# A change to a kernel

A Trainium2 kernel in raw Bass. Each change is traced through the code before it is run; then its result is given, and at the end why.

## The inputs

From the reference program:

~~~python
kernel_name = 'mk_perceiver_d1_seqx_r4_b1d950'
~~~

The reference program's inputs, by name, type and shape:

~~~text
x: float32 [64, 32, 256]
ctx_1024: float32 [64, 257, 256]
L0_xattn_Wq: float32 [256, 256]
L0_xattn_bq: float32 [256]
L0_xattn_Wk: float32 [256, 256]
L0_xattn_bk: float32 [256]
L0_xattn_Wv: float32 [256, 256]
L0_xattn_bv: float32 [256]
L0_xattn_Wo: float32 [256, 256]
L0_xattn_bo: float32 [256]
L0_attn_norm_w: float32 [256]
L0_attn_in_proj_w: float32 [256, 5152]
L0_attn_conv_w: float32 [3072, 4]
L0_attn_conv_b: float32 [3072]
L0_attn_dt_bias: float32 [32]
L0_attn_A_log: float32 [32]
L0_attn_D: float32 [32]
L0_attn_gate_norm_w: float32 [2048]
L0_attn_out_proj_w: float32 [2048, 256]
L0_ffn_W1: float32 [1024, 256]
L0_ffn_b1: float32 [1024]
L0_ffn_W2: float32 [256, 1024]
L0_ffn_b2: float32 [256]
~~~

## The kernel

This version passes the check below. Parts that the changes do not touch are left out, as marked.

~~~python
from contextlib import ExitStack
import numpy as np
import concourse.bass as bass
from concourse import mybir
F32 = mybir.dt.float32
BF16 = mybir.dt.bfloat16
ALU = mybir.AluOpType
ACT = mybir.ActivationFunctionType
AX = mybir.AxisListType
ds = bass.ds
P = 128
B, L, D = 64, 32, 256
S = 257
NH, HD = 16, 16
T = B * L
NT = T // P
BT = P // L
DC = D // P
KC = 2
SW = S + 1
HG = 4
NG = NH // HG
LN_EPS = 1e-5
MH, MP = 32, 64
MG, MN = 8, 64
HPG = MH // MG
TAPS = 4
D_IN = MH * MP
CONV = D_IN + 2 * MG * MN
D_PROJ = D_IN + CONV + MH
CH = D_IN // P
CB = MG * MN // P
CC = CONV // P
RMS_EPS = 1e-5
LOG_CUT, LOG_TOP = 40.0, 80.0
LOG_INF = 88.722839
LOG_FLOOR = -200.0
QSCALE = float(HD) ** -0.5
def wait(eng, sem, value):
    if not (isinstance(value, int) and value <= 0):
        eng.wait_ge(sem, value)
class Shared:
    def __init__(self, nc, ctx):
        def sb(name, shape, dt=F32):
            return ctx.enter_context(nc.sbuf_tensor(name, shape, dt))
# ... lines 46 to 52 left out
        self.in_w = ctx.enter_context(nc.semaphore("in_mixer_w"))
def const_masks(pool, sh, qmask, omask, made):
    n = 0
    def done(ins):
        nonlocal n
        n += 1
        ins.then_inc(made, 1)
        pool.wait_ge(made, n)
    def select(t, pattern, base, mult, op=ALU.is_ge, fill=0.0):
        done(pool.affine_select(out=t, in_=t, compare_op=op, fill=fill, base=base,
                                pattern=pattern, channel_multiplier=mult))
    done(pool.memset(sh.ident[:, :], 0.0))
    select(sh.ident[:, :], [[-1, P]], 0, 1, ALU.not_equal, 1.0)
    later = sh.later[:, :].rearrange("p (b s) -> p b s", b=BT)
    done(pool.memset(sh.later[:, :], 1.0))
    select(later, [[-L, BT], [-1, L]], -1, 1)
    select(later, [[L, BT], [0, L]], L - 1, -1)
    causal = sh.causal[:, :].rearrange("p (b t) -> p b t", b=BT)
    done(pool.memset(sh.causal[:, :], 1.0))
    select(causal, [[L, BT], [1, L]], 0, -1)
    select(causal, [[-L, BT], [0, L]], 0, 1)
    done(pool.memset(qmask[:, :], 1.0))
    select(qmask[:, :], [[-HD, 8]], 0, 1)
# ... lines 76 to 81 left out
N_MASKS = 14
def query_phase(nc, a, sh, at):
    with ExitStack() as ctx:
        def sb(name, shape, dt=F32):
            return ctx.enter_context(nc.sbuf_tensor(name, shape, dt))
        def sem(name):
            return ctx.enter_context(nc.semaphore(name))
# ... lines 89 to 102 left out
        pT = ctx.enter_context(nc.psum_tensor("q_pT", [P, 2, 512], F32))
        pQ = ctx.enter_context(nc.psum_tensor("q_pQ", [P, 2, 512], F32))
        pV = ctx.enter_context(nc.psum_tensor("q_pV", [P, 512], F32))
# ... lines 106 to 109 left out
        tailT_ps, tailT_ok, vtail_ps, vtail_ok, out_v, bqs_ok, x_ok = (
            sem(n) for n in ("tailT_ps", "tailT_ok", "vtail_ps", "vtail_ok", "out_v", "bqs_ok", "x_ok"))
        x_rows = a["x"].rearrange("(t b) l d -> t (b l) d", b=BT)
        with nc.Block() as block:
            @block.sync
            def _(sp):
                def load_x(t, b):
                    sp.dma_start(xin[:, b, :], x_rows[ds(t, 1), :, :].rearrange("a p d -> p (a d)")
                                 ).then_inc(in_x[b], 16)
                load_x(0, 0)
                load_x(1, 1)
                sp.dma_start(wq[:], a["wq"].rearrange("(c p) n -> p c n", p=P)).then_inc(in_w, 16)
                sp.dma_start(bq[:], a["bq"].rearrange("(c p) -> p c", p=P), allow_slow_non_contiguous=True).then_inc(in_w, 16)
                sp.dma_start(bo[:], a["bo"].partition_broadcast(P)).then_inc(in_w, 16)
                sp.dma_start(tail_rows[:], a["ctx"][:, S - 1, :]).then_inc(in_tail, 16)
                sp.dma_start(at.wk[:], a["wk"].rearrange("(c p) n -> p c n", p=P)).then_inc(in_v, 16)
                sp.dma_start(at.wv[:], a["wv"].rearrange("(c p) n -> p c n", p=P)).then_inc(in_v, 16)
                sp.dma_start(at.wo[:], a["wo"].rearrange("(c p) n -> p c n", p=P)).then_inc(in_v, 16)
                sp.dma_start(at.bk[:], a["bk"].rearrange("(c p) -> p c", p=P), allow_slow_non_contiguous=True).then_inc(in_v, 16)
                sp.dma_start(at.bv[:], a["bv"].partition_broadcast(P)).then_inc(in_v, 16)
                with sp.Fori(1, NT // 2) as i:
                    for b in range(2):
                        sp.wait_ge(x_ok, 2 * i + b - 1)
                        load_x(2 * i + b, b)
                sp.wait_ge(vtail_ok, 1)
                sp.dma_start(at.vtail_dram, vtail[:]).then_inc(out_v, 16)
                sp.wait_ge(out_v, 16)
            @block.gpsimd
            def _(pool):
                const_masks(pool, sh, at.qmask, at.omask, made)
            @block.scalar
            def _(act):
                act.wait_ge(in_w, 48)
                act.activation(bqs[:], bq[:], ACT.Copy, scale=QSCALE).then_inc(bqs_ok, 1)
                act.wait_ge(bqs_ok, 1)
                act.wait_ge(tailT_ps, 1)
                act.activation(at.tailT[:], pV[:, 0:DC * B].rearrange("p (c b) -> p c b", c=DC),
                               ACT.Copy).then_inc(tailT_ok, 1)
                def step(t, b):
                    act.wait_ge(var_ok, t + 1)
                    act.activation(std[:, b:b + 1], var[:, b:b + 1], ACT.Sqrt).then_inc(std_ok, 1)
                    act.wait_ge(xnT_ps, t + 1)
                    act.activation(xnT[:, b], pT[:, b, 0:D].rearrange("p (c n) -> p c n", c=DC),
                                   ACT.Copy).then_inc(xnT_ok, 1)
                    act.wait_ge(q_ps, t + 1)
                    for c in range(DC):
                        act.activation(at.qT[:, c, ds(t * P, P)], pQ[:, b, c * P:(c + 1) * P], ACT.Identity,
                                       bias=bqs[:, c:c + 1], scale=QSCALE).then_inc(q_ok, 1)
                with act.Fori(0, NT // 2) as i:
                    for b in range(2):
                        step(2 * i + b, b)
            @block.vector
            def _(dve):
                dve.wait_ge(made, N_MASKS)
                dve.tensor_reduce(sh.upto[:, :], sh.causal[:, :].rearrange("p (b t) -> p t b", b=BT),
                                  AX.X, ALU.add).then_inc(made_dve, 1)
                dve.memset(at.v[:, :, KC * D:], 0.0).then_inc(made_dve, 1)
                dve.wait_ge(in_w, 48)
                def tile(t, b):
                    k = 4 * t
                    dve.wait_ge(in_x[b], (t - b) * 8 + 16)
                    dve.bn_stats(stats[:, b, :], xin[:, b, :]).then_inc(small, 1)
                    dve.wait_ge(small, k + 1)
                    dve.tensor_tensor(sh.x[:, ds(t, 1), :].rearrange("p a d -> p (a d)"), xin[:, b, :], bo[:],
                                      ALU.add).then_inc(small, 1)
                    dve.bn_aggr(mv[:, b, :], stats[:, b, :]).then_inc(small, 1)
                    dve.wait_ge(small, k + 3)
                    dve.tensor_scalar(var[:, b:b + 1], mv[:, b, 1:2], LN_EPS, None, ALU.add).then_inc(var_ok, 1)
                    dve.wait_ge(std_ok, t + 1)
                    dve.reciprocal(rstd[:, b:b + 1], std[:, b:b + 1]).then_inc(small, 1)
                    dve.wait_ge(small, k + 4)
                    dve.tensor_scalar(xn[:, b, :], xin[:, b, :], mv[:, b, 0:1], rstd[:, b:b + 1],
                                      ALU.subtract, ALU.mult).then_inc(x_ok, 1)
                with dve.Fori(0, NT // 2) as i:
                    for b in range(2):
                        tile(2 * i + b, b)
                dve.wait_ge(vtail_ps, 1)
                dve.wait_ge(in_v, 80)
                dve.tensor_tensor(vtail[:], pV[0:B, 128:128 + D], at.bv[0:B, :], ALU.add).then_inc(vtail_ok, 1)
            @block.tensor
            def _(pe):
                pe.wait_ge(made, N_MASKS)
                pe.wait_ge(in_tail, 16)
                for c in range(DC):
                    ins = pe.transpose(pV[:, c * B:(c + 1) * B], tail_rows[:, c * P:(c + 1) * P],
                                       sh.ident[0:B, 0:B])
                ins.then_inc(tailT_ps, 1)
                pe.wait_ge(tailT_ok, 1)
                pe.wait_ge(in_v, 80)
                for c in range(DC):
                    ins = pe.matmul(pV[0:B, 128:128 + D], at.tailT[:, c, :], at.wv[:, c, :],
                                    start=(c == 0), stop=(c == DC - 1))
                ins.then_inc(vtail_ps, 1)
                pe.wait_ge(in_w, 48)
                def tile(t, b):
                    pe.wait_ge(x_ok, t + 1)
                    for c in range(DC):
                        ins = pe.transpose(pT[:, b, c * P:(c + 1) * P], xn[:, b, c * P:(c + 1) * P], sh.ident[:])
                    ins.then_inc(xnT_ps, 1)
                    pe.wait_ge(xnT_ok, t + 1)
                    for c in range(DC):
                        for e in range(DC):
                            ins = pe.matmul(pQ[:, b, c * P:(c + 1) * P], wq[:, e, c * P:(c + 1) * P],
                                            xnT[:, b, e, :], start=(e == 0), stop=(e == DC - 1))
                    ins.then_inc(q_ps, 1)
                with pe.Fori(0, NT // 2) as i:
                    for b in range(2):
                        tile(2 * i + b, b)
class Attention:
    def __init__(self, nc, ctx):
        def sb(name, shape, dt=F32):
            return ctx.enter_context(nc.sbuf_tensor(name, shape, dt))
        self.qT = sb("qT", [P, DC, T])
        self.wk = sb("wk", [P, DC, D])
        self.wv = sb("wv", [P, DC, D])
        self.wo = sb("wo", [P, DC, D])
        self.bk = sb("bk", [P, DC])
        self.bv = sb("bv", [P, D])
        self.tailT = sb("tailT", [P, DC, B])
        self.qmask = sb("qmask", [P, 8])
        self.omask = sb("omask", [P, D])
        self.v = sb("v", [P, 2, KC * D + 64])
        self.vtail_dram = nc.dram_tensor("vtail_dram", (B, D), F32).ap()
def attention_phase(nc, a, sh, at):
    with ExitStack() as ctx:
        def sb(name, shape, dt=F32):
            return ctx.enter_context(nc.sbuf_tensor(name, shape, dt))
        def ps(name):
            return ctx.enter_context(nc.psum_tensor(name, [P, 512], F32))
        def sem(name):
            return ctx.enter_context(nc.semaphore(name))
        NBUF = 4
        rows = sb("ctx_rows", [P, NBUF, KC * D])
        vtb = sb("vtb", [P, NBUF, D])
        ctxT = sb("ctxT", [P, 2, DC, SW])
        kT = sb("kT", [P, 2, DC, SW])
        qbd = sb("qbd", [P, 2, DC, 8 * L])
        prob = sb("prob", [P, 2, NG, SW])
        nmax = sb("nmax", [P, 2, NG])
        rsum = sb("rsum", [P, 2, NG])
        rinv = sb("rinv", [P, 2, NG])
        probT = sb("probT", [P, 2, 2, KC, P])
        tailpv = sb("tailpv", [P, 2, D])
        omr = sb("omr", [P, 2, D])
        oadd = sb("oadd", [P, 2, D])
        onrm = sb("onrm", [P, 2, D])
        oT = sb("oT", [P, DC, P])
        pX = [ps(f"a_pX{i}") for i in range(3)]
        pS = [ps(f"a_pS{i}") for i in range(2)]
        pP = ps("a_pP")
        pO = ps("a_pO")
        pY = ps("a_pY")
        in_rows = [sem(f"in_rows{i}") for i in range(NBUF)]
        in_vtb = [sem(f"in_vtb{i}") for i in range(NBUF)]
        (ctxT_ps, k_ps, v_ps, s_ps, pT_ps, o_ps, oT_ps, y_ps) = (sem("a_" + n) for n in (
            "ctxT_ps", "k_ps", "v_ps", "s_ps", "pT_ps", "o_ps", "oT_ps", "y_ps"))
        (ctxT_ok, k_ok, p_ok) = (sem("a_" + n) for n in ("ctxT_ok", "k_ok", "p_ok"))
        (tail_ok, v_ok, max_ok, pT_ok, rinv_ok, oadd_ok, onrm_ok, oT_ok, x1_ok) = (
            sem("a_" + n) for n in ("tail_ok", "v_ok", "max_ok", "pT_ok", "rinv_ok", "oadd_ok", "onrm_ok",
                                    "oT_ok", "x1_ok"))
        (qbd_ok, tailpv_ok, omr_ok) = (sem("a_" + n) for n in ("qbd_ok", "tailpv_ok", "omr_ok"))
        ctx_rows = a["ctx"][:, 0:KC * P, :].rearrange("b (p j) d -> b p (j d)", j=KC)
        def steps(eng, step, last):
            step(0, 0, 0)
            for j in range(1, BT + 1):
                step(j, j, 0)
            with eng.Fori(1, NT - 1) as t:
                for j in range(1, BT + 1):
                    step(t * BT + j, j, t)
            for j in range(1, BT):
                step((NT - 1) * BT + j, j, NT - 1)
            last()
        with nc.Block() as block:
            @block.sync
            def _(sp):
                def load(k, i):
                    sp.dma_start(rows[:, i, :], ctx_rows[ds(k, 1), :, :].rearrange("a p n -> p (a n)")
                                 ).then_inc(in_rows[i], 16)
                    sp.dma_start(vtb[:, i, :], at.vtail_dram[ds(k, 1), :].rearrange("a n -> (a n)")
                                 .partition_broadcast(P)).then_inc(in_vtb[i], 16)
                for i in range(NBUF):
                    load(i, i)
                sp.dma_start(sh.w_in[:], a["in_w"].rearrange("(c p) n -> p c n", p=P)).then_inc(sh.in_w, 16)
                sp.dma_start(sh.w_out[:], a["out_w"].rearrange("(j p) n -> p j n", p=P)).then_inc(sh.in_w, 16)
                with sp.Fori(1, B // NBUF) as t:
                    for i in range(NBUF):
                        sp.wait_ge(ctxT_ps, t * NBUF + i - NBUF + 1)
                        sp.wait_ge(tailpv_ok, t * NBUF + i - NBUF + 1)
                        load(t * NBUF + i, i)
            @block.gpsimd
            def _(pool):
                def spread_q(k, i):
                    for c in range(DC):
                        ins = pool.tensor_tensor(
                            qbd[:, i, c, :].rearrange("p (h l) -> p h l", h=8),
                            at.qT[:, c, ds(k * L, L)].unsqueeze(1).broadcast_to((P, 8, L)),
                            at.qmask[:, :].unsqueeze(2).broadcast_to((P, 8, L)), ALU.mult)
                    ins.then_inc(qbd_ok, 1)
                def tail_and_mask(k, i, r):
                    pool.wait_ge(in_vtb[r], (k - r) * 4 + 16)
                    pool.wait_ge(rinv_ok, k + 1)
                    pool.tensor_tensor(tailpv[:, i, :].rearrange("p (g d) -> p g d", g=NG),
                                       vtb[:, r, :].rearrange("p (g d) -> p g d", g=NG),
                                       prob[:, i, :, S - 1:S].broadcast_to((P, NG, D // NG)),
                                       ALU.mult).then_inc(tailpv_ok, 1)
                    pool.tensor_tensor(omr[:, i, :].rearrange("p (g d) -> p g d", g=NG),
                                       at.omask[:, :].rearrange("p (g d) -> p g d", g=NG),
                                       rinv[:, i, :].unsqueeze(2).broadcast_to((P, NG, D // NG)),
                                       ALU.mult).then_inc(omr_ok, 1)
                def step(k, j, t):
                    if not isinstance(k, int) or k > 0:
                        tail_and_mask(k - 1, (j - 1) % 2, (j - 1) % NBUF)
                    if not (isinstance(k, int) and k == B - 1):
                        pool.wait_ge(s_ps, 4 * k)
                        spread_q(k + 1, (j + 1) % 2)
                spread_q(0, 0)
                steps(pool, step, lambda: tail_and_mask(B - 1, 1, NBUF - 1))
            @block.scalar
            def _(act):
                def keys(k, i, c):
                    act.wait_ge(k_ps, 2 * k + c + 1)
                    act.activation(kT[:, i, c, 0:S], pX[1 + c][:, 0:S], ACT.Identity,
                                   bias=at.bk[:, c:c + 1]).then_inc(k_ok, 1)
                def ctx_t(k, i):
                    act.wait_ge(ctxT_ps, k + 1)
                    act.activation(ctxT[:, i, :, 0:KC * P],
                                   pX[0][:, :].rearrange("p (c s) -> p c s", c=DC), ACT.Copy
                                   ).then_inc(ctxT_ok, 1)
                def step(k, j, t):
                    more = not (isinstance(k, int) and k == B - 1)
                    if more:
                        ctx_t(k + 1, (j + 1) % 2)
                    if not isinstance(k, int) or k > 0:
                        wait(act, tailpv_ok, k - 1)
                    for g in range(NG):
                        act.wait_ge(max_ok, 4 * k + g + 1)
                        act.activation(prob[:, j % 2, g, 0:S], pS[g % 2][:, 0:S], ACT.Exp,
                                       bias=nmax[:, j % 2, g:g + 1],
                                       accum_out=rsum[:, j % 2, g:g + 1]).then_inc(p_ok, 1)
                        if more and g % 2 == 1:
                            keys(k + 1, (j + 1) % 2, g // 2)
                ctx_t(0, 0)
                keys(0, 0, 0)
                keys(0, 0, 1)
                steps(act, step, lambda: None)
            @block.vector
            def _(dve):
                def tail(k, i):
                    dve.tensor_copy(ctxT[:, i, :, S - 1:S], at.tailT[:, :, ds(k, 1)]).then_inc(tail_ok, 1)
                def values(k, i):
                    dve.wait_ge(v_ps, k + 1)
                    dve.tensor_tensor(at.v[:, i, 0:KC * D].rearrange("p (j n) -> p j n", j=KC),
                                      pX[0][:, :].rearrange("p (j n) -> p j n", j=KC),
                                      at.bv[:, :].unsqueeze(1).broadcast_to((P, KC, D)), ALU.add
                                      ).then_inc(v_ok, 1)
                def row_max(k, i, g):
                    dve.wait_ge(s_ps, 4 * k + g + 1)
                    dve.tensor_reduce(nmax[:, i, g:g + 1], pS[g % 2][:, 0:S], AX.X, ALU.max,
                                      negate=True).then_inc(max_ok, 1)
                def prob_t(k, h):
                    dve.wait_ge(pT_ps, 2 * k + h + 1)
                    dve.tensor_copy(probT[:, h].rearrange("p g j n -> p (g j n)"), pP[:, :]).then_inc(pT_ok, 1)
                def recip(k, i):
                    dve.wait_ge(p_ok, 4 * k + 4)
                    dve.reciprocal(rinv[:, i, :], rsum[:, i, :]).then_inc(rinv_ok, 1)
                def norm(k, i):
                    dve.wait_ge(o_ps, k + 1)
                    dve.wait_ge(tailpv_ok, k + 1)
                    dve.tensor_tensor(oadd[:, i, :].rearrange("p (g d) -> p g d", g=NG),
                                      pO[:, :].rearrange("p (g d) -> p g d", g=NG)[:, :, 0:D // NG],
                                      tailpv[:, i, :].rearrange("p (g d) -> p g d", g=NG),
                                      ALU.add).then_inc(oadd_ok, 1)
                    dve.wait_ge(omr_ok, k + 1)
                    dve.wait_ge(oadd_ok, k + 1)
                    dve.tensor_tensor(onrm[:, i, :], oadd[:, i, :], omr[:, i, :], ALU.mult).then_inc(onrm_ok, 1)
                def out_t(k, j, t):
                    dve.wait_ge(oT_ps, k + 1)
                    if j == 0:
                        wait(dve, y_ps, t)
                    dve.tensor_reduce(oT[:, :, j * L:(j + 1) * L],
                                      pY[:, 0:D].rearrange("p (c h l) -> p c l h", c=DC, h=HG),
                                      AX.X, ALU.add).then_inc(oT_ok, 1)
                    if j == BT - 1:
                        dve.wait_ge(y_ps, t + 1)
                        x = sh.x[:, ds(t, 1), :].rearrange("p a d -> p (a d)")
                        dve.tensor_tensor(x, x, pY[:, D:2 * D], ALU.add).then_inc(x1_ok, 1)
                def step(k, j, t):
                    first = isinstance(k, int) and k == 0
                    more = not (isinstance(k, int) and k == B - 1)
                    if more:
                        tail(k + 1, (j + 1) % 2)
                    if not first:
                        recip(k - 1, (j - 1) % 2)
                    for h in range(2):
                        row_max(k, j % 2, 2 * h)
                        row_max(k, j % 2, 2 * h + 1)
                        if not first:
                            prob_t(k - 1, h)
                    if not first:
                        norm(k - 1, (j - 1) % 2)
                    if more:
                        values(k + 1, (j + 1) % 2)
                    if not first:
                        out_t(k - 1, j - 1, t)
                tail(0, 0)
                values(0, 0)
                def last():
                    recip(B - 1, 1)
                    prob_t(B - 1, 0)
                    prob_t(B - 1, 1)
                    norm(B - 1, 1)
                    out_t(B - 1, BT - 1, NT - 1)
                steps(dve, step, last)
            @block.tensor
            def _(pe):
                def ctx_t(k, i, r):
                    pe.wait_ge(in_rows[r], (k - r) * 4 + 16)
                    wait(pe, v_ok, k)
                    for c in range(DC):
                        for s in range(KC):
                            ins = pe.transpose(pX[0][:, (c * KC + s) * P:(c * KC + s + 1) * P],
                                               rows[:, r, s * D + c * P:s * D + (c + 1) * P], sh.ident[:])
                    ins.then_inc(ctxT_ps, 1)
                def keys(k, i, c):
                    if c == 0:
                        pe.wait_ge(ctxT_ok, k + 1)
                        pe.wait_ge(tail_ok, k + 1)
                        wait(pe, k_ok, 2 * k)
                    for e in range(DC):
                        ins = pe.matmul(pX[1 + c][:, 0:S], at.wk[:, e, c * P:(c + 1) * P],
                                        ctxT[:, i, e, 0:S], start=(e == 0), stop=(e == DC - 1))
                    ins.then_inc(k_ps, 1)
                def values(k, i):
                    for s in range(KC):
                        for e in range(DC):
                            ins = pe.matmul(pX[0][:, s * D:(s + 1) * D], ctxT[:, i, e, s * P:(s + 1) * P],
                                            at.wv[:, e, :], start=(e == 0), stop=(e == DC - 1))
                    ins.then_inc(v_ps, 1)
                def scores(k, i, g):
                    if g == 0:
                        pe.wait_ge(qbd_ok, k + 1)
                    pe.wait_ge(k_ok, 2 * k + g // 2 + 1)
                    wait(pe, p_ok, 4 * k + g - 1)
                    pe.matmul(pS[g % 2][:, 0:S], qbd[:, i, g // 2, (g % 2) * P:(g % 2 + 1) * P],
                              kT[:, i, g // 2, 0:S], start=True, stop=True).then_inc(s_ps, 1)
                def prob_t(k, i, h):
                    pe.wait_ge(p_ok, 4 * k + 2 * h + 2)
                    wait(pe, pT_ok, 2 * k + h)
                    for g in range(2):
                        for s in range(KC):
                            ins = pe.transpose(pP[:, (g * KC + s) * P:(g * KC + s + 1) * P],
                                               prob[:, i, 2 * h + g, s * P:(s + 1) * P], sh.ident[:])
                    ins.then_inc(pT_ps, 1)
                def pv(k, i, g):
                    if g == 0:
                        wait(pe, oadd_ok, k)
                        pe.wait_ge(v_ok, k + 1)
                    pe.wait_ge(pT_ok, 2 * k + g // 2 + 1)
                    for s in range(KC):
                        ins = pe.matmul(pO[:, g * P:(g + 1) * P], probT[:, g // 2, g % 2, s, :],
                                        at.v[:, i, s * D + g * 64:s * D + g * 64 + P],
                                        start=(s == 0), stop=(s == KC - 1))
                    if g == NG - 1:
                        ins.then_inc(o_ps, 1)
                def out_t(k, i, j, t):
                    pe.wait_ge(onrm_ok, k + 1)
                    wait(pe, oT_ok, k)
                    if j == 0:
                        wait(pe, x1_ok, t)
                    for c in range(DC):
                        ins = pe.transpose(pY[:, c * P:(c + 1) * P], onrm[:, i, c * P:(c + 1) * P], sh.ident[:])
                    ins.then_inc(oT_ps, 1)
                    if j == BT - 1:
                        pe.wait_ge(oT_ok, k + 1)
                        for c in range(DC):
                            ins = pe.matmul(pY[:, D:2 * D], oT[:, c, :], at.wo[:, c, :],
                                            start=(c == 0), stop=(c == DC - 1))
                        ins.then_inc(y_ps, 1)
                def step(k, j, t):
                    first = isinstance(k, int) and k == 0
                    more = not (isinstance(k, int) and k == B - 1)
                    i, p = j % 2, (j - 1) % 2
                    for h in range(2):
                        scores(k, i, 2 * h)
                        if more and h == 0:
                            ctx_t(k + 1, (j + 1) % 2, (j + 1) % NBUF)
                        scores(k, i, 2 * h + 1)
                        if not first:
                            prob_t(k - 1, p, h)
                        if more:
                            keys(k + 1, (j + 1) % 2, h)
                        if not first:
                            pv(k - 1, p, 2 * h)
                            pv(k - 1, p, 2 * h + 1)
                    if more:
                        values(k + 1, (j + 1) % 2)
                    if not first:
                        out_t(k - 1, p, j - 1, t)
                ctx_t(0, 0, 0)
                keys(0, 0, 0)
                keys(0, 0, 1)
                values(0, 0)
                def last():
                    p = 1
                    for h in range(2):
                        prob_t(B - 1, p, h)
                        pv(B - 1, p, 2 * h)
                        pv(B - 1, p, 2 * h + 1)
                    out_t(B - 1, p, BT - 1, NT - 1)
                steps(pe, step, last)
class Chain:
    def __init__(self, eng, sem, per):
        self.eng, self.sem, self.per = eng, sem, per
    def begin(self, u, before=0):
        self.base, self.n = u * self.per + before, 0
    def __call__(self, ins):
        ins.then_inc(self.sem, 1)
        self.n += 1
    def settled(self, back=0):
        self.eng.wait_ge(self.sem, self.base + self.n - back)
    def end(self):
        assert self.n == self.per, (self.n, self.per)
def mamba_phase(nc, a, sh):
    NU = NT // 2
    W2 = 2 * P
    with ExitStack() as ctx:
        def sb(name, shape, dt=F32):
            return ctx.enter_context(nc.sbuf_tensor(name, shape, dt))
        def sem(name):
            return ctx.enter_context(nc.semaphore("m_" + name))
        norm_w = sb("norm_w", [P, DC])
        gate_w = sb("gate_w", [P, CH])
        conv_w = sb("conv_w", [P, CC, TAPS])
        conv_b = sb("conv_b", [P, CC])
        dskip = sb("dskip", [P, CH])
        dt_b = sb("dt_b", [P, MH])
        a_log = sb("a_log", [P, MH])
        a_over = sb("a_over", [P, MH])
        a_lo = sb("a_lo", [P, MH])
        a_hi = sb("a_hi", [P, MH])
        onecol = sb("onecol", [P, 2 * P])
        stats = sb("m_stats", [P, NT, 6])
        mv = sb("m_mv", [P, NT, 2])
        tmp = sb("m_tmp", [P, 2, NT])
        vv = sb("m_vv", [P, 2, NT])
        sd = sb("m_sd", [P, 2, NT])
        rs = sb("m_rs", [P, 2, NT])
        h = sb("m_h", [P, 2, D])
        xr = sb("m_xr", [P, 2, D])
        xrT = sb("m_xrT", [P, DC, W2])
        dtx = sb("dtx", [P, 2, MH])
        dtn = sb("dtn", [P, 2, MH])
        dtu = sb("dtu", [P, 2, MH])
        dtr = sb("dtr", [P, 2, MH])
        dtz = sb("dtz", [P, 2, MH])
        dtz2 = sb("dtz2", [P, 2, MH])
        dtp = sb("dtp", [P, 2, MH])
        dt = sb("dt", [P, 2, MH])
        la = sb("la", [P, 2, MH])
        r_ = sb("m_r", [P, 2, MH * L])
        dec = sb("dec", [P, 2, MH * L])
        xc = sb("xc", [P, CH + CB, W2])
        cpre = sb("cpre", [P, CB, W2])
        cz = sb("cz", [P, CB, 2, W2])
        gm = sb("gm", [P, 2, MG * P])
        sz = sb("sz", [P, CH, W2])
        s2 = sb("s2", [P, 2, MG, P])
        gv = sb("gv", [P, 2, MG])
        gsd = sb("gsd", [P, 2, MG])
        gr = sb("gr", [P, 2, MG])
        xt = sb("xt", [P, 2, 2, W2])
        wt = sb("wt", [P, 2, 2, HPG, P])
        gg = sb("gg", [P, 2, 2, W2])
        sq = sb("sq", [P, 2, 2, W2])
        pA = ctx.enter_context(nc.psum_tensor("m_pA", [P, 512], F32))
        pC = [ctx.enter_context(nc.psum_tensor(f"m_pC{i}", [P, 512], F32)) for i in range(2)]
        pZ = ctx.enter_context(nc.psum_tensor("m_pZ", [P, 512], F32))
        pM = ctx.enter_context(nc.psum_tensor("m_pM", [P, 1024], F32))
        pT = [ctx.enter_context(nc.psum_tensor(f"m_pT{i}", [P, 512], F32)) for i in range(2)]
        pO = (pT[0][:, :], pT[1][:, :], pM[:, 0:512], pM[:, 512:1024])
        (in_p, one_ok, w_ok, a_split, a_own, aexp_ok, a_ok) = (
            sem(n) for n in ("in_p", "one_ok", "w_ok", "a_split", "a_own", "aexp_ok", "a_ok"))
        (own, vv_ok, xr_ok, nabs_ok, la_ok, taps_ok, gm_ok, wv_ok, yadd_ok, gv_ok, gr_ok, acc_ok) = (
            sem(n) for n in ("own", "vv_ok", "xr_ok", "nabs_ok", "la_ok", "taps_ok", "gm_ok", "wv_ok",
                             "yadd_ok", "gv_ok", "gr_ok", "acc_ok"))
        (sd_ok, xrT_ok, dtu_ok, dec_e, tap0_ok, silu_ok, z_ok, xt_ok, sq_ok, gsd_ok) = (
            sem(n) for n in ("sd_ok", "xrT_ok", "dtu_ok", "dec_e", "tap0_ok", "silu_ok", "z_ok", "xt_ok",
                             "sq_ok", "gsd_ok"))
        (r_ok, dec_ok, wp_ok, gate_ok, s2_ok) = (sem(n) for n in ("r_ok", "dec_ok", "wp_ok", "gate_ok", "s2_ok"))
        (xrT_ps, dt_ps, m_ps, conv_ps, z_ps, g_ps, xt_ps, y_ps, ss_ps, o_ps) = (
            sem(n) for n in ("xrT_ps", "dt_ps", "m_ps", "conv_ps", "z_ps", "g_ps", "xt_ps", "y_ps", "ss_ps",
                             "o_ps"))
        FREE = 1
        NPAR = 7 + 1
        NCP = CC // 2
        AHEAD = 2 * CB // 2
        NS = MG // 2
        OWN = 23 + (TAPS - 2) * CC
        def pair(s):
            return MG + s if s < AHEAD else s - AHEAD
        def conv_out(j):
            return xc[:, j, :] if j < CH + CB else cpre[:, j - CH - CB, :]
        def weights(eng, g, q):
            return eng.tensor_tensor(
                wt[:, g % 2, q, :, :].rearrange("p h (b t) -> p h b t", b=BT),
                gm[:, q, g * P:(g + 1) * P].rearrange("p (b t) -> p b t", b=BT).unsqueeze(1)
                .broadcast_to((P, HPG, BT, L)),
                dec[:, q, HPG * g * L:HPG * (g + 1) * L].rearrange("p (h t) -> p h t", h=HPG).unsqueeze(2)
                .broadcast_to((P, HPG, BT, L)), ALU.mult)
        def passes(body):
            def run(eng):
                with eng.Fori(0, NU - 1) as u:
                    body(u, True)
                body(NU - 1, False)
            return run
        with nc.Block() as block:
            @block.sync
            def _(sp):
                with nc.allow_non_contiguous_dma(reason="a few small parameters"):
                    sp.dma_start(norm_w[:], a["norm_w"].rearrange("(c p) -> p c", p=P)).then_inc(in_p, 16)
                    sp.dma_start(gate_w[:], a["gate_w"].rearrange("(j p) -> p j", p=P)).then_inc(in_p, 16)
                    sp.dma_start(conv_w[:], a["conv_w"].rearrange("(j p) k -> p j k", p=P)).then_inc(in_p, 16)
                    sp.dma_start(conv_b[:], a["conv_b"].rearrange("(j p) -> p j", p=P)).then_inc(in_p, 16)
                    for i in range(2):
                        sp.dma_start(dskip[i * MP:(i + 1) * MP, :],
                                     a["D"].rearrange("(j i) -> i j", i=2)[i, :].partition_broadcast(MP)
                                     ).then_inc(in_p, 16)
                    sp.dma_start(dt_b[:], a["dt_bias"].partition_broadcast(P)).then_inc(in_p, 16)
                    sp.dma_start(a_log[:], a["A_log"].partition_broadcast(P)).then_inc(in_p, 16)
            @block.gpsimd
            def _(pool):
                pool.memset(cz[:], 0.0).then_inc(one_ok, 1)
                pool.memset(onecol[:, :], 0.0).then_inc(one_ok, 1)
                pool.wait_ge(one_ok, 2)
                pool.memset(onecol[:, P - 1:P], 1.0).then_inc(one_ok, 1)
                pool.wait_ge(in_p, 16 * NPAR)
                pool.wait_ge(sh.in_w, 32)
                pool.tensor_tensor(sh.w_out[:], sh.w_out[:], gate_w[:, :].unsqueeze(2).broadcast_to((P, CH, D)),
                                   ALU.mult).then_inc(w_ok, 1)
                def group_weights(u, g):
                    if g >= 2:
                        pool.wait_ge(y_ps, MG * u + g - 1)
                    weights(pool, g, 1).then_inc(wp_ok, 1)
                def gate(u, g):
                    pool.wait_ge(yadd_ok, FREE + 2 * (MG * u + g + 1))
                    pool.wait_ge(z_ok, FREE + MG * u + g + 1)
                    z = sz[:, 2 * g:2 * g + 2, :]
                    pool.tensor_tensor(z, gg[:, g % 2, :, :], z, ALU.mult).then_inc(gate_ok, 1)
                def pair_sum(u, g):
                    pool.wait_ge(sq_ok, MG * u + g + 1)
                    v = sq[:, g % 2, :, :].rearrange("p e (q n) -> p e q n", q=2)
                    pool.tensor_tensor(s2[:, :, g, :], v[:, 0, :, :], v[:, 1, :, :], ALU.add).then_inc(s2_ok, 1)
                def body(u, more):
                    for q in range(2):
                        if q == 0:
                            pool.wait_ge(la_ok, u + 1)
                        pool.tensor_tensor(r_[:, q, :].rearrange("p (h t) -> p h t", h=MH),
                                           la[:, q, :].unsqueeze(2).broadcast_to((P, MH, L)),
                                           sh.upto[:, :].unsqueeze(1).broadcast_to((P, MH, L)),
                                           ALU.mult).then_inc(r_ok, 1)
                    for q in range(2):
                        pool.wait_ge(dec_e, 2 * u + q + 1)
                        d = dec[:, q, :].rearrange("p (h t) -> p h t", h=MH)
                        pool.tensor_tensor(d, d, dt[:, q, :].unsqueeze(2).broadcast_to((P, MH, L)),
                                           ALU.mult).then_inc(dec_ok, 1)
                    pool.wait_ge(dec_ok, 2 * u + 2)
                    pool.wait_ge(gm_ok, 2 * u + 2)
                    group_weights(u, 0)
                    group_weights(u, 1)
                    for g in range(MG):
                        gate(u, g)
                        if g + 2 < MG:
                            group_weights(u, g + 2)
                        if g >= 1:
                            pair_sum(u, g - 1)
                    pair_sum(u, MG - 1)
                passes(body)(pool)
            @block.scalar
            def _(act):
# ... lines 689 to 705 left out
                def silu(u, s):
                    act.wait_ge(taps_ok, CC * u + 2 * s + 2)
                    j = 2 * pair(s)
                    if j < CH + CB:
                        ins = act.activation(xc[:, j:j + 2, :], xc[:, j:j + 2, :], ACT.Silu)
                    else:
                        k = j - CH - CB
                        for g in range(2):
# ... lines 714 to 716 left out
                def silu_z(u, g):
                    act.wait_ge(z_ps, MG * u + g + 1)
                    act.activation(sz[:, 2 * g:2 * g + 2, :].rearrange("p j n -> p (j n)"), pZ[:, :],
                                   ACT.Silu).then_inc(z_ok, 1)
                def tokens_t(u):
                    act.wait_ge(xrT_ps, u + 1)
                    for c in range(DC):
                        act.activation(xrT[:, c, :], pA[:, c * W2:(c + 1) * W2], ACT.Copy,
                                       scale=norm_w[:, c:c + 1]).then_inc(xrT_ok, 1)
                def dt_exp(u):
                    act.wait_ge(nabs_ok, u + 1)
                    act.activation(dtu[:], dtn[:], ACT.Exp).then_inc(dtu_ok, 1)
                def dec_exp(u, q):
                    act.wait_ge(m_ps, 2 * u + q + 1)
                    act.activation(dec[:, q, :], pM[:, :], ACT.Exp).then_inc(dec_e, 1)
# ... lines 732 to 737 left out
                def square(u, g):
                    act.wait_ge(gate_ok, MG * u + g + 1)
                    if g >= 2:
                        act.wait_ge(s2_ok, MG * u + g - 1)
                    act.activation(sq[:, g % 2, :, :], sz[:, 2 * g:2 * g + 2, :], ACT.Square).then_inc(sq_ok, 1)
                def gate_sqrt(u):
                    act.wait_ge(gv_ok, FREE + u + 1)
                    act.activation(gsd[:], gv[:], ACT.Sqrt).then_inc(gsd_ok, 1)
# ... lines 746 to 795 left out
            def _(dve):
# ... lines 797 to 874 left out
                def taps(u, s):
                    dve.wait_ge(tap0_ok, CC * u + 2 * s + 2)
                    for k in range(1, TAPS):
                        for i in range(2):
# ... lines 879 to 881 left out
                            if k > 1:
                                own_.settled(back=1 if i == 0 or k < TAPS - 1 else 0)
                            ins = stt(out, new, conv_w[:, j, TAPS - 1 - k:TAPS - k], out, ALU.mult, ALU.add)
                            if k < TAPS - 1:
                                own_(ins)
                            else:
                                ins.then_inc(taps_ok, 1)
                def masked(u, q):
                    dve.wait_ge(g_ps, 2 * u + q + 1)
                    tt(gm[:, q, :].rearrange("p (g n) -> p g n", g=MG),
                       pM[:, :].rearrange("p (g n) -> p g n", g=MG),
                       sh.causal[:, :].unsqueeze(1).broadcast_to((P, MG, P)), ALU.mult).then_inc(gm_ok, 1)
                def group_weights(u, g):
                    if g == 0:
                        dve.wait_ge(gm_ok, 2 * u + 2)
                        dve.wait_ge(dec_ok, 2 * u + 2)
                    weights(dve, g, 0).then_inc(wv_ok, 1)
# ... lines 899 to 921 left out
                def body(u, more):
# ... lines 923 to 931 left out
                    for k in range(4, MG):
                        taps(u, AHEAD + k)
                        skip_add(u, k - 4)
                        group_weights(u, k - 2)
                        if k == 6 and more:
                            norms(u + 1)
                    skip_add(u, 4)
# ... lines 939 to 973 left out
            def _(pe):
                pe.wait_ge(sh.in_w, 32)
                def project(out, col):
                    for c in range(DC):
                        ins = pe.matmul(out, sh.w_in[:, c, col:col + P], xrT[:, c, :],
                                        start=(c == 0), stop=(c == DC - 1))
                    return ins
                def conv(u, s):
                    wait(pe, taps_ok, CC * u + 2 * s - 2)
                    for i in range(2):
                        ins = project(pC[s % 2][:, i * W2:(i + 1) * W2], D_IN + (2 * pair(s) + i) * P)
                    ins.then_inc(conv_ps, 1)
                def gate(u, g):
                    pe.wait_ge(z_ok, FREE + MG * u + g)
                    for i in range(2):
                        ins = project(pZ[:, i * W2:(i + 1) * W2], (2 * g + i) * P)
                    ins.then_inc(z_ps, 1)
                def decays(u, q):
                    pe.wait_ge(r_ok, 2 * u + q + 1)
                    if q == 0:
                        pe.wait_ge(acc_ok, FREE + 2 * MG * u)
                    else:
                        pe.wait_ge(dec_e, 2 * u + 1)
                    for i in range(2):
# ... lines 998 to 1000 left out
                def products(u, q):
                    if q == 0:
                        pe.wait_ge(silu_ok, NCP * u + AHEAD)
                        pe.wait_ge(dec_e, 2 * u + 2)
                    else:
                        pe.wait_ge(gm_ok, 2 * u + 1)
                    tok = slice(q * P, (q + 1) * P)
# ... lines 1008 to 1020 left out
                def scan(u, g):
# ... lines 1022 to 1024 left out
                    if g < 2:
                        pe.wait_ge(gm_ok, 2 * u + 2)
                    else:
                        pe.wait_ge(yadd_ok, FREE + 2 * (MG * u + g - 1))
                    for q in range(2):
# ... lines 1030 to 1046 left out
                def out(u, q, i):
# ... lines 1048 to 1050 left out
                    elif i < 2:
                        pe.wait_ge(xt_ok, MG * (u + 1))
                    else:
                        pe.wait_ge(yadd_ok, FREE + 2 * MG * (u + 1))
                    for g in (2 * i, 2 * i + 1):
# ... lines 1056 to 1060 left out
                def head_t(u):
                    pe.wait_ge(xr_ok, 2 * u + 2)
                    if not isinstance(u, int):
                        pe.wait_ge(gv_ok, FREE + u - 1)
                    for c in range(DC):
# ... lines 1066 to 1127 left out
FH = 4 * D
FC = FH // P
QB = 127.0
Q_EPS = 1e-5
ROUND = 1.5 * 2.0 ** 23
def ffn_phase(nc, a, sh):
    with ExitStack() as ctx:
        def sb(name, shape, dt=F32):
            return ctx.enter_context(nc.sbuf_tensor("f_" + name, shape, dt))
        def pt(name, shape, dt=F32):
            return ctx.enter_context(nc.psum_tensor("f_" + name, shape, dt))
        def sem(name):
            return ctx.enter_context(nc.semaphore("f_" + name))
# ... lines 1141 to 1187 left out
        wrow = (w1[:, :, :].rearrange("p j n -> p (j n)"), w2[:, :, :].rearrange("p c n -> p (c n)"))
        out_rows = a["out"].rearrange("(t b) l d -> t (b l) d", b=BT)
        OWN = 13
        def steps(eng, step):
            for t in range(3):
                step(t, t % 2)
            with eng.Fori(1, NT // 2 - 1) as i:
                step(2 * i + 1, 1)
                step(2 * i + 2, 0)
            step(NT - 1, 1)
        with nc.Block() as block:
            @block.sync
            def _(sp):
                sp.dma_start(w1[:], a["w1"].rearrange("(j p) n -> p j n", p=P)).then_inc(in_w, 16)
                sp.dma_start(w2[:], a["w2"].rearrange("(c p) n -> p c n", p=P)).then_inc(in_w, 16)
                sp.dma_start(b1[:], a["b1"].partition_broadcast(P)).then_inc(in_b, 16)
                sp.dma_start(b2[:], a["b2"].partition_broadcast(P)).then_inc(in_b, 16)
                def step(t, b):
                    sp.wait_ge(y_ok, t + 1)
                    sp.dma_start(out_rows[ds(t, 1), :, :].rearrange("a p d -> p (a d)"), y[:, b, :]
                                 ).then_inc(stored[b], 16)
                steps(sp, step)
                for b in range(2):
                    sp.wait_ge(stored[b], 16 * (NT // 2))
            @block.gpsimd
            def _(pool):
                pool.memset(ones[:, :], 1.0).then_inc(ones_ok, 1)
                pool.wait_ge(in_b, 32)
                def step(t, b):
                    wait(pool, y_ok, t - 1)
                    pool.tensor_tensor(xb[:, b, :], sh.x[:, ds(t, 1), :].rearrange("p a d -> p (a d)"), b2[:, :],
                                       ALU.add).then_inc(xb_ok, 1)
                steps(pool, step)
            @block.scalar
            def _(act):
                act.wait_ge(var_ok, 1)
                act.activation(sd[:, :], var[:, :], ACT.Sqrt).then_inc(sd_ok, 1)
                for i in range(4):
                    act.wait_ge(wT_ps, i + 1)
                    if i < 2:
                        dst = w1T[:, i, :]
                    else:
                        dst = w2T[:, 4 * (i - 2):4 * (i - 1), :].rearrange("p j n -> p (j n)")
                    act.activation(dst, pW[i % 2][:, :], ACT.Copy).then_inc(wT_ok, 1)
                def quant1_t(t):
                    act.wait_ge(q1T_ps, t + 1)
                    act.activation(q1T[:, :, :].rearrange("p c n -> p (c n)"), pT1[:, 0:D], ACT.Copy,
                                   bias=-ROUND).then_inc(q1T_ok, 1)
                def step(t, b):
                    act.wait_ge(h1_ok, t + 1)
                    act.activation(ge[:, b, :], h1[:, :], ACT.Gelu).then_inc(ge_ok, 1)
                    if not (isinstance(t, int) and t == NT - 1):
                        quant1_t(t + 1)
                    act.wait_ge(q2T_ps, t + 1)
                    act.activation(q2T[:, :, :].rearrange("p j n -> p (j n)"), pT2[:, :], ACT.Copy,
                                   bias=-ROUND).then_inc(q2T_ok, 1)
                quant1_t(0)
                steps(act, step)
            @block.vector
            def _(dve):
# ... lines 1248 to 1307 left out
                def step(t, b):
                    last = isinstance(t, int) and t == NT - 1
                    own_.begin(t, before=ahead)
                    dve.wait_ge(h_ps, t + 1)
                    wait(dve, ge_ok, t)
                    stt(h1[:, :], p1[:, :], so[:, 0, b:b + 1], b1[:, :], ALU.mult, ALU.add).then_inc(h1_ok, 1)
                    if not (isinstance(t, int) and t == 0):
                        final(t - 1, 1 - b)
                    if not last:
                        quant1(t + 1, 1 - b)
                    dve.wait_ge(ge_ok, t + 1)
                    wait(dve, q2T_ps, t)
                    quantise(q2[:, :], q2a[:, :], ge[:, b, :], 1, b).then_inc(q2_ok, 1)
                    if not last:
                        own_.end()
                own_.begin(0)
# ... lines 1324 to 1328 left out
            def _(pe):
                pe.wait_ge(ones_ok, 1)
                pe.wait_ge(wsum_ok, 2)
                pe.matmul(pT1[:, 0:2], ones[:, :], wsum[:, :], start=True, stop=True).then_inc(wsum_ps, 1)
                pe.wait_ge(id_ok, 1)
                for i in range(4):
                    if i % 2 == 0:
                        pe.wait_ge(tern_ok, i // 2 + 1)
                    if i >= 2:
                        pe.wait_ge(wT_ok, i - 1)
                    for n in range(FC):
                        if i < 2:
                            src = tern[:, 0, n * D + i * P:n * D + (i + 1) * P]
                        else:
                            src = tern[:, 1, (n % 2) * FH + (4 * (i - 2) + n // 2) * P:][:, 0:P]
                        ins = pe.transpose(pW[i % 2][:, n * P:(n + 1) * P], src, identb[:, :])
                    ins.then_inc(wT_ps, 1)
                pe.wait_ge(wT_ok, 4)
                def first(t):
                    pe.wait_ge(q1_ok, t + 1)
                    for c in range(DC):
                        ins = pe.transpose(pT1[:, c * P:(c + 1) * P], q1[:, c * P:(c + 1) * P], sh.ident[:, :])
                    ins.then_inc(q1T_ps, 1)
                    pe.wait_ge(q1T_ok, t + 1)
                    wait(pe, h1_ok, t)
                    for i in range(2):
                        for c in range(DC):
                            ins = pe.matmul(p1[:, i * 512:(i + 1) * 512], q1T[:, c, :],
                                            w1T[:, c, i * 512:(i + 1) * 512], start=(c == 0), stop=(c == DC - 1))
                    ins.then_inc(h_ps, 1)
                def step(t, b):
                    if not (isinstance(t, int) and t == NT - 1):
                        first(t + 1)
                    pe.wait_ge(q2_ok, t + 1)
                    for j in range(FC):
                        ins = pe.transpose(pT2[:, j * P:(j + 1) * P], q2[:, j * P:(j + 1) * P], sh.ident[:, :])
                    ins.then_inc(q2T_ps, 1)
                    pe.wait_ge(q2T_ok, t + 1)
                    wait(pe, y_ok, t)
                    for j in range(FC):
                        ins = pe.matmul(p2[:, 0:D], q2T[:, j, :], w2T[:, j, :], start=(j == 0), stop=(j == FC - 1))
                    ins.then_inc(y_ps, 1)
                first(0)
                steps(pe, step)
NAMES = {
# ... lines 1374 to 1393 left out
def kernel(**inputs):
# ... lines 1395 to 1398 left out
    for short, name in NAMES.items():
        v = np.ascontiguousarray(inputs[name])
        arrays["in_" + short] = v
        a[short] = nc.dram_tensor("in_" + short, v.shape, mybir.dt.from_np(v.dtype), kind="ExternalInput").ap()
    a["out"] = nc.dram_tensor("out_0", (B, L, D), F32, kind="ExternalOutput").ap()
# ... lines 1404 to 1406 left out
~~~

## The check

Each version is built for the chip and then run in the instruction-level simulator with its race detector on. The run must end, and the outputs must be finite and agree with the reference within bounds. A version can fail by a data race, a semaphore race, a deadlock, NaN or inf, wrong values, a read of memory that it has not written, or a refusal by the build. The simulator fills memory that was never written with NaN and refuses most reads of bytes that still belong to an earlier tile. The race detector takes semaphore waits and drains, with what follows from them, as order. Queue order serves between TensorE's matmuls and transposes, except in the row-tile case below; on another engine it does not order a compute instruction's write after an earlier compute instruction's read, whatever the distance. It also counts as data races, when nothing orders them, two engines on one PSUM bank and 32-partition quadrant, reads included; two matmuls from different row tiles of one tiling mode into one bank and quadrant; and two Pool instructions in which different Q7 cores both read or both write the same 16 partitions, the cores being counted from each operand's start partition. A wait on an engine's compute instruction covers its earlier compute instructions. Most reads of SBUF or PSUM bytes last written under another tensor's name are refused, padding included.

## Change 1, to the kernel above

~~~diff
--- before.py
+++ after.py
@@ -403,17 +403,18 @@
                     for h in range(2):
                         row_max(k, j % 2, 2 * h)
                         row_max(k, j % 2, 2 * h + 1)
+                        if h == 0 and (j > 1 or not isinstance(t, int) or t > 0):
+                            out_t(k - 2, (j - 2) % BT, t if j > 1 else t - 1)
                         if not first:
                             prob_t(k - 1, h)
+                    if more:
+                        values(k + 1, (j + 1) % 2)
                     if not first:
                         norm(k - 1, (j - 1) % 2)
-                    if more:
-                        values(k + 1, (j + 1) % 2)
-                    if not first:
-                        out_t(k - 1, j - 1, t)
                 tail(0, 0)
                 values(0, 0)
                 def last():
+                    out_t(B - 2, BT - 2, NT - 1)
                     recip(B - 1, 1)
                     prob_t(B - 1, 0)
                     prob_t(B - 1, 1)
@@ -494,23 +495,24 @@
                         if more and h == 0:
                             ctx_t(k + 1, (j + 1) % 2, (j + 1) % NBUF)
                         scores(k, i, 2 * h + 1)
+                        if h == 0 and (j > 1 or not isinstance(t, int) or t > 0):
+                            out_t(k - 2, i, (j - 2) % BT, t if j > 1 else t - 1)
                         if not first:
                             prob_t(k - 1, p, h)
                         if more:
                             keys(k + 1, (j + 1) % 2, h)
+                            if h == 1:
+                                values(k + 1, (j + 1) % 2)
                         if not first:
                             pv(k - 1, p, 2 * h)
                             pv(k - 1, p, 2 * h + 1)
-                    if more:
-                        values(k + 1, (j + 1) % 2)
-                    if not first:
-                        out_t(k - 1, p, j - 1, t)
                 ctx_t(0, 0, 0)
                 keys(0, 0, 0)
                 keys(0, 0, 1)
                 values(0, 0)
                 def last():
                     p = 1
+                    out_t(B - 2, 0, BT - 2, NT - 1)
                     for h in range(2):
                         prob_t(B - 1, p, h)
                         pv(B - 1, p, 2 * h)
~~~

### Trace

1. The diff, hunk by hunk.
 - DVE `step`: adds `out_t(k - 2, (j - 2) % BT, ...)` after the h = 0 row maxima (`oT`, `pY`, `sh.x`, `oT_ps`, `oT_ok`, `y_ps`, `x1_ok`). It moves `values(k + 1, ...)` ahead of `norm(k - 1, ...)` (`pX[0]`, `at.v`, `v_ps`, `v_ok`) and drops the old `out_t(k - 1, ...)`.
 - DVE `last`: adds `out_t(B - 2, BT - 2, NT - 1)`.
 - PE `step`: adds `out_t(k - 2, i, ...)` after the second score (`onrm`, `pY`). It moves `values(k + 1, ...)` inside h = 1, before `pv(k - 1, p, 2)` and `pv(k - 1, p, 3)` (`pX[0]`, `pO`, `at.v`), and drops the old `out_t`.
 - PE `last`: adds `out_t(B - 2, 0, BT - 2, NT - 1)`.

2. Does the delayed `out_t` cover each k exactly once? B = 64, BT = 4, NT = 16.
 - k = 0 (j = 0) and k = 1 (j = 1) have t = 0 as an int, so both skip.
 - j = 2, 3, 4 at t = 0 give `out_t` 0, 1, 2 with row blocks 0, 1, 2 and t = 0.
 - In the loop at t = 1, j = 1: k = 5 gives `out_t(3, 3, 0)`, since (1 - 2) % 4 = 3. j = 2 gives `out_t(4, 0, 1)`.
 - At the end, t = 15: j = 1 gives (59, 3, 14), j = 2 gives (60, 0, 15), j = 3 gives (61, 1, 15). `last` adds 62 with block 2, then 63 with block 3.

 All 64 are covered in order, on both engines alike. On PE the slot `i = j % 2` equals (k - 2) % 2, and 62 has slot 0. Indices close.

3. Is `onrm` overwritten before PE's later transpose reads it? `out_t(k - 2)` on PE reads slot k % 2 during step k. The next writer of that slot is `norm(k)` in DVE step k + 1. DVE step k already ran `dve.wait_ge(oT_ps, k + 1)` with k - 2 put in, that is `oT_ps >= k - 1`, which is incremented by that transpose. DVE step k itself runs `norm(k - 1)`, on the other slot. Closed by the `oT_ps` wait.

4. Does `oadd`, a DVE write after a DVE read, stay ordered? `norm(k)` rewrites the slot read by the multiply of `norm(k - 2)`. Earlier in step k + 1 DVE waits for `oT_ps` of `out_t(k - 1)`; PE issued that after `pe.wait_ge(onrm_ok, k + 1)` with k - 1 put in, `onrm_ok >= k`, so the multiply of k - 2 is finished. Closed.

5. `pY` and `oT`: PE's `wait(pe, oT_ok, k)` still holds each transpose until the preceding reduce. At block 3 PE waits for the fourth reduce, then increments `y_ps`, and DVE waits `y_ps >= t + 1` before adding into `sh.x`. At block 0 PE waits `x1_ok >= t` and DVE waits `y_ps >= t`. With t - 1 at j = 1 the counts match: k = 3 expects `y_ps >= 1`, the first increment. Producer and consumer counts agree.

6. Can the new order deadlock? Take k = 5. PE issues scores 0 and 1 and `ctx_t(6)` (needing `v_ok >= 6`, given by `values(5)` in DVE step 4). Then `out_t(3)` needs `onrm_ok >= 4`, from `norm(3)` in DVE step 4. That norm waited `o_ps >= 4`, from PE step 4. DVE runs row maxima 0 and 1, which need only those two scores, then waits for the transposes and releases `oT_ok`, which lets PE's output matmul run and releases `y_ps`. PE goes on to `prob_t(4, 0)`, `keys(6, 0)` and the first two `pv`. In h = 1 `keys(6, 1)` and `values(6)` need no DVE work that comes after DVE's `values(6)`. Then `pv(4, 2)` needs `pT_ok >= 10`, given by DVE's `prob_t(4, 1)`, issued before `values(6)`. `norm(4)` then gets `o_ps >= 5`. No cycle appears; `last` runs `out_t(62)` first on both engines, with `norm(62)` done in step 63.

7. `pX[0]` with the earlier PE `values`: its transposes were evacuated by ACT's `ctx_t`, and `keys(k + 1, i, 0)` waits `ctxT_ok >= k + 2` before it. DVE's read in `values` waits `v_ps >= k + 2`, and the next `ctx_t` on PE waits `v_ok`. The bank is ordered.

8. Is `at.v` ordered between DVE's moved write and PE's reads? It has two slots: `self.v = sb("v", [P, 2, KC * D + 64])`. In step k DVE writes slot (j + 1) % 2 through `at.v[:, i, 0:KC * D]`. In the same step `pv(k - 1, p, g)` reads with p = (j - 1) % 2, which is the same slot.

 Trip k = 1, j = 1: DVE's `values(2, 0)` writes slot 0, all 512 columns, and PE's `pv(0, 0, 0..3)` reads slot 0. For g = 2 the read covers columns s·256 + 128 to s·256 + 255; for g = 3 it covers s·256 + 192 to s·256 + 319. In-range columns overlap the write.

9. What waits stand between them at k = 1? PE order is now: `pv(0, 0, 0)`, `pv(0, 0, 1)`, scores 2 and 3, `prob_t(0, 0, 1)`, `keys(2, 0, 1)`, `values(2, 0)` with `ins.then_inc(v_ps, 1)`, then `pv(0, 0, 2)` and `pv(0, 0, 3)`. DVE's write waits `dve.wait_ge(v_ps, k + 1)`, here `v_ps >= 3`. That increment covers the first two `pv` but not g = 2 and g = 3, which are issued after it.

 DVE's earlier waits in the step (`s_ps >= 8`, `pT_ps >= 2`) are also met before those two. `o_ps >= 1`, the only count that the g = 3 matmul raises, is awaited in `norm(0, 0)`, now placed after `values`. In the old text `norm` preceded `values`, so the same wait covered the write.

10. Could PE's side give the order instead? `pv` g = 2 waits `pT_ok >= 2`, raised by DVE's `prob_t(0, 1)`, which precedes DVE's `values(2, 0)`. So PE's read and DVE's write both become ready once that copy and PE's `values` are done. The `v_ok >= 1` wait at g = 0 concerns `values(0)`. PE's next wait on a later `v_ok` is in `ctx_t` of the following step, after the reads. Neither direction is ordered. As the Trainium skill's architecture page states, engines run in parallel and synchronise only through semaphores, so unsynchronised access to one memory is a hazard.

11. A middle trip, k = 30 (j = 2): write slot 1 by `values(31)`, read slot 1 by `pv(29)`; the same gap. At k = 63 `more` is false and no `values` runs, so only the earlier trips are affected.

12. Remaining places. `omr` and `tailpv`: Pool's wait on `rinv_ok` comes from `recip` at the start of a DVE step, after the previous step's `norm`; unchanged. No new tensor, operand kind or shape is introduced, so legality and first writes are unaffected.

13. Weighing: index arithmetic, `onrm`, `pY` and progress all close. The write of `at.v` by DVE's `values(k + 1)` against the reads by `pv(k - 1, 2)` and `pv(k - 1, 3)` has no order, from k = 1 onward on every schedule. Stale or replaced values may follow, but the unordered SBUF access is met first. The forecast is a data race.

Verdict before the run: it fails with a data race (chance of passing: 3 in 100).

### Result

The version failed with a data race.

~~~text
RaceCondition: Single-core race (core 0)
WRITE(v) without proper synchronization with prior op READ(v) which is PE instruction #157, but this WRITE is only synchronized with PE instructions through #156.
Prior Instruction I-1335 :  PE Matmult wait:S[a_pT_ok]>=2 out=[dt.float32@a_pO_set+256:[[512, 128], [1, 128]]] in=[dt.float32@v_set+128:[[1152, 128], [1, 128]], dt.float32@probT_set+512:[[1024, 128], [1, 128]]] start_tensor_calc=True stop_tensor_calc=False tile_size=(128, 128) tile_position=(0, 0) 
Current Instruction I-856 : DVE TensorTensor wait:S[a_v_ps]>=3 out=[dt.float32@v_set:[[1152, 128], [1, 512]]] in=[dt.float32@a_pX0_set:[[512, 128], [1, 512]], dt.float32@bv_set:[[256, 128], [0, 2], [1, 256]]] op=AluOpType.add  update:S[a_v_ok]++1
~~~

## Trying a fix

Steps 8 and 9 found it: I-1335 is `pv(0, 0, 2)`, reading `v_set+128`, PE #157; I-856 is DVE's `values(2, 0)`, whose `a_v_ps` >= 3 orders it only through #156. The moved write needs `o_ps >= k` first, and keeps its place ahead of `norm`.

~~~diff
--- before.py
+++ after.py
@@ -409,4 +409,5 @@
                             prob_t(k - 1, h)
                     if more:
+                        wait(dve, o_ps, k)
                         values(k + 1, (j + 1) % 2)
                     if not first:
~~~

`o_ps` reaches k with the last `pv(k - 1, p, 3)`, which follows every read of the slot; at k = 0 `wait` emits nothing. PE needs only `prob_t(k - 1, 1)` to get there, already issued by DVE, so no cycle forms. `ctx_t(k + 2)` takes its `v_ok` a step later. The delayed `out_t` counts close for all 64 trips. What remains is a second fault hidden behind the first, which the recount did not find. Chance of passing: 93 in 100.

The patched version passed the check.

The pass confirms that the added wait holds the write until `pv(k - 1, p, 3)` is done, so the fault is cured; the patched version was not run on a chip. Both moves and the delayed `out_t` stay. Given up is the overlap of DVE's `values` with the last two `pv`. The forecast's "PE needs only `prob_t(k - 1, 1)`" is false: `scores(k, i, 3)` also waits for `p_ok >= 4k + 2`, from ACT.

## Why change 1 failed

A semaphore count raised by a compute instruction vouches for that instruction and for earlier compute instructions on its queue, not for later ones; the rule comes from the message and from the check's text. Before the change two things guarded the slot: PE issued all four `pv` before `values`, and `norm`, with its `o_ps` wait, came first on DVE. A chip can be harmed too: DVE may overwrite the values while PE still reads them.

The trace in hindsight. The forecast was right, by the real cause. Steps 8 to 10 decided it and hold: same slot, a `v_ps` count that covers only the first two `pv`, and a `pT_ok` wait that does not order the reads against the write. The patched version keeps the delayed `out_t` and the new places of `values` on both engines, and its pass settles in the simulator the doubts closed in steps 2 to 7 on counts, `onrm`, `oadd`, `pY`, progress and `pX[0]`.

To carry over. When an instruction that raises a semaphore is moved ahead of others on its queue, check which of their reads and writes its count used to cover, and whether the conflicting accesses on another engine are still ordered after them, by that count or by another.
